# A change to a kernel

A Trainium2 kernel in raw Bass for eight cores. Each change is traced through the code before it is run; then its result is given, and at the end why.

## The inputs

From the reference program:

~~~python
kernel_name = 'mk_seq_preln_d1_jaxref_1024_9df861'
~~~

The reference program's inputs, by name, type and shape, before any split over the cores:

~~~text
L0_attn_x: float32 [4, 4096, 1024]
L0_attn_W_qkv: float32 [3072, 1024]
L0_attn_conv_w: float32 [3072, 1, 4]
L0_attn_W_z: float32 [1024, 1024]
L0_attn_W_b: float32 [16, 1024]
L0_attn_W_a: float32 [16, 1024]
L0_attn_dt_bias: float32 [16]
L0_attn_A_log: float32 [16]
L0_attn_W_out: float32 [1024, 1024]
L0_ffn_G1_R: float32 [1, 32, 4, 32]
L0_ffn_G2_R: float32 [4, 16, 1, 16]
L0_ffn_G1_I: float32 [1, 32, 4, 32]
L0_ffn_G2_I: float32 [4, 16, 1, 16]
L0_ffn_bias_real: float32 [512]
L0_ffn_bias_imag: float32 [512]
~~~

## The kernel

This version passes the check below. Parts that the changes do not touch are left out, as marked.

~~~python
import numpy as np
import contextlib
import concourse.bass as bass
import concourse.mybir as mybir
F32 = mybir.dt.float32
BF16 = mybir.dt.bfloat16
AF = mybir.ActivationFunctionType
ALU = mybir.AluOpType
H, HD, D, CDIM = 16, 64, 1024, 3072
TT = 512
SPLIT = 5
MASKNEG = -57344.0
NW, NB, NK, NR = 6, 6, 3, 4
def host_prep(inputs):
# ... lines 15 to 34 left out
    prow[:, 0] = np.where(isa > 0, dtb[hh], 0.0)
    prow[:, 1] = np.where(isa > 0, alog[hh], 0.0)
    sel = np.zeros((128, 128), np.float32)
    mask32 = np.zeros((128, 32), np.float32)
    for q in range(128):
        if r[q] < 16:
# ... lines 41 to 46 stand in the diff
            bones32[par * 64:(par + 1) * 64, cc, 2 * cc + par] = 1.0
    bones = np.kron(np.eye(2, dtype=np.float32), np.ones((64, 64), np.float32))
    stc = np.zeros((73, 512), np.float32)
    stc[0:3] = 1.0
    stc[9:] = np.tile(np.repeat(np.eye(64, dtype=np.float32), 2, axis=1), (1, 4))
    mvc = np.zeros((73, 2, 512), np.float32)
    mvc[3:6, 0] = -1.0
# ... lines 54 to 75 stand in the diff
    for core in range(8):
        b, half = core // 2, core % 2
        m = dict(common)
        m["x"] = np.ascontiguousarray(x[b])
        m["half"] = np.array([[half]], np.int32)
        in_maps.append(m)
    return in_maps
K_, V_, Q_, Z_ = 8, 16, 0, 24
class Plan:
# ... lines 85 to 125 left out
        self.bank = {}
    def own(self, u):
        return self.npre <= u < self.nt
    def o(self, u):
        return u - self.npre
# ... lines 131 to 142 left out
def build_program():
    nc = bass.Bass("TRN2", target_bir_lowering=False)
    es = contextlib.ExitStack()
    def din(name, shape):
        return nc.dram_tensor(name, list(shape), F32, kind="ExternalInput").ap()
    def dint(name, shape, dt):
        return nc.dram_tensor(name, list(shape), dt, kind="Internal").ap()
    d_x = din("x", [8 * TT, D])
    d_half = nc.dram_tensor("half", [1, 1], mybir.dt.int32, kind="ExternalInput").ap()
    d_w = din("wcat", [32, 128, 1024])
    d_wout = din("woutd", [128, 8192])
    d_wab = din("wab", [128, 256])
    d_cw = din("cw", [128, 96])
# ... lines 156 to 161 stand in the diff
    d_i128 = din("i128", [128, 128])
# ... lines 163 to 170 stand in the diff
    escr = dint("escr", [SPLIT, 16, 4, 128], BF16)
    sb = lambda name, shape, dt=BF16: es.enter_context(nc.sbuf_tensor(name, shape, dt))[:]
    wout = sb("s_wout", [128, 8, 1024])
    wbig = sb("s_wbig", [128, 8, 1024])
# ... lines 175 to 192 left out
    rr = sb("s_rr", [128, 1024], F32)
    st = [sb(f"s_st{i}", [73, TT]) for i in range(2)]
    mv = [sb(f"s_mv{i}", [73, 1024]) for i in range(2)]
    S_f = sb("s_S", [128, 8, 64], F32)
    S_0 = sb("s_S0", [128, 8, 64])
    Sx = [sb(f"s_Sx{i}", [128, 3, 64], F32) for i in range(2)]
    Sb = [sb(f"s_Sb{i}", [128, 3, 64]) for i in range(2)]
    xa = [sb(f"s_xa{i}", [128, D], F32) for i in range(2)]
    x2 = [sb(f"s_x2{i}", [128, D], F32) for i in range(4)]
# ... lines 202 to 205 left out
    gA = sb("s_gA", [128, 256], F32)
# ... lines 207 to 211 left out
    gam = [sb(f"s_gam{i}", [128, 32], F32) for i in range(2)]
    gcol = sb("s_gcol", [128, 1], F32)
# ... lines 214 to 216 left out
    wab = sb("s_wab", [128, 8, 32])
# ... lines 218 to 223 stand in the diff
    bones32 = sb("s_bones32", [128, 8, 32])
    i128f = sb("s_i128f", [128, 128], F32)
# ... lines 226 to 235 stand in the diff
    pA = es.enter_context(nc.psum_tensor("pA", [128, 1024], F32))[:]
    pO = es.enter_context(nc.psum_tensor("pO", [128, 512], F32))[:]
    sems = {}
    def sem(name):
        if name not in sems:
            sems[name] = es.enter_context(nc.semaphore(name))
        return sems[name]
# ... lines 243 to 251 left out
    def tensor_program(p):
        pe = nc.tensor
        NPRE, NOWN, NT = p.npre, p.nown, p.nt
# ... lines 255 to 257 left out
        def ring(key, name, val):
            k = ring_at[0] % 4
            ring_at[0] += 1
            p.bank[key] = k
            if ring_free[k]:
                pe.wait_ge(sem(ring_free[k][0]), ring_free[k][1])
            ring_free[k] = (name, val)
            return pR[k]
# ... lines 266 to 269 left out
        def first_turn(m):
            pe.wait_ge(sem("v_norm"), m + 1)
# ... lines 272 to 274 left out
            for dc in range(8):
                ins = pe.transpose(out=pb[:, chunk(dc)], in_=lnx[m % 2][:, chunk(dc)], identity=i128b)
            ins.then_inc(sem("pe_first"), 1)
        def proj(u, cc):
            i = p.wpos[(u, cc)]
            pe.wait_ge(sem(p.wload[i][0]), p.wload[i][1])
            if p.own_halo(u, cc):
                if cc == 0:
                    pe.wait_ge(sem("g_lhalo"), 1)
                ps = ring(("halo", cc), "v_ownhalo", cc + 1)
                for dc in range(8):
                    ins = pe.matmul(ps[:, 0:4], wr[i % NW][:, chunk(dc)], lhalo[:, dc, :],
                                    start=(dc == 0), stop=(dc == 7))
                ins.then_inc(sem("pe_ownhalo"), 1)
            if cc >= Z_:
                ps = ring((u, cc), "a_z", 8 * p.o(u) + cc - Z_ + 1)
            else:
                ps = ring((u, cc), *p.evac[(u, cc)])
            for dc in range(8):
                ins = pe.matmul(ps, wr[i % NW][:, chunk(dc)], lnxT[u % 2][:, dc, :],
                                start=(dc == 0), stop=(dc == 7))
            ins.then_inc(sem("pe_proj"), 1)
        def conv(u, cc):
# ... lines 298 to 304 left out
            ps = ring(("conv", u, cc), "a_silu", i + 1)
            for tap in range(4):
                ins = pe.matmul(ps, dg[:, cc, chunk(tap)], pre[:, i % NB, tap:tap + 512],
                                start=(tap == 0), stop=(tap == 3))
            ins.then_inc(sem("pe_conv"), 1)
        def ksum(u, j):
# ... lines 311 to 316 left out
            for c in range(4):
                ins = pe.matmul(pG[32 * c:32 * c + 32, 256:384], bones32[:, j, :],
# ... lines 319 to 321 left out
        def gates_ab(u):
# ... lines 323 to 328 left out
                pe.wait_ge(sem("v_gam"), u)
            for ab in range(2):
                for dc in range(8):
                    for c in range(4):
                        ins = pe.matmul(pG[32 * c:32 * c + 16, 128 * ab:128 * ab + 128],
# ... lines 334 to 337 left out
            pe.wait_ge(sem("a_ek"), u + 1)
            pe.wait_ge(sem("v_rhs"), u + 1)
# ... lines 340 to 343 left out
            pe.matmul(pG[:, 0:32], sel, rhs32, start=True, stop=True).then_inc(sem("pe_gturn"), 1)
        def decay(u, i):
# ... lines 346 to 350 left out
            for c in range(4):
                ins = pe.matmul(pA[:, c * 256:(c + 1) * 256], st[k % 2][:, chunk(c)], m4[:, c],
                                start=(c % 2 == 0), stop=(c % 2 == 1))
            ins.then_inc(sem("pe_decay"), 1)
        def qk(u, i):
# ... lines 356 to 358 left out
            for c in range(4):
                for par in range(2):
                    rows = slice(par * 64, par * 64 + 64)
                    ins = pe.matmul(pA[:, par * 512 + c * 128:par * 512 + (c + 1) * 128],
# ... lines 363 to 380 stand in the diff
            ins.then_inc(sem("pe_state"), 1)
        def attend(u, i):
            k, a = 8 * p.o(u) + i, 8 * u + i
            pe.wait_ge(sem("v_p"), k + 1)
# ... lines 385 to 391 stand in the diff
                              vt[a % NR][:, c, par * 64:par * 64 + 64],
                              dsb[k % 2][:, par * 512 + c * 128:par * 512 + (c + 1) * 128],
                              start=(c == 0), stop=False, tile_position=(0, par * 64))
            for c in range(4):
                for par in range(2):
                    rows = slice(par * 64, par * 64 + 64)
                    s_in = S_0[rows, i, :] if c == 0 else Sb[k % 2][rows, c - 1, :]
                    ins = pe.matmul(pO[rows, chunk(c)], s_in, eb[rows, i, chunk(c)],
                                    start=False, stop=(c == 3),
                                    tile_position=(par * 64, par * 64))
            ins.then_inc(sem("pe_attend"), 1)
        def sums(u, k):
# ... lines 404 to 410 left out
            for e in range(2):
                pe.matmul(pA[:, e * 512:(e + 1) * 512], bones, osq[e], start=True, stop=False)
                ins = pe.matmul(pA[:, e * 512:(e + 1) * 512], bonesq, qsq[:, e, :],
                                start=False, stop=True)
            ins.then_inc(sem("pe_ss"), 1)
        def out_part(u, c, hf, ps, a, b):
            for cc in range(a, b):
                if c == 0 and hf == 0 and cc % 2 == 0:
                    pe.wait_ge(sem("v_gated"), 4 * p.o(u) + cc // 2 + 1)
                ins = pe.matmul(ps, og[:, cc, chunk(c)], wout[:, cc, hf * 512:(hf + 1) * 512],
                                start=(cc == 0), stop=(cc == 7))
            if b == 8:
                ins.then_inc(sem("pe_out"), 1)
        def out_bank(u, c, hf):
            if p.o(u) == 0 and c == 0 and hf == 0:
                pe.wait_ge(sem("c_wout"), 16)
            return ring(("out", u, c, hf), "v_x2", 8 * p.o(u) + 2 * c + hf + 1)
# ... lines 428 to 438 stand in the diff
                    ins = pe.matmul(ps, ln2T[n % 2][:, dk, :], wbig[:, dk, hf * 512:(hf + 1) * 512],
                                    start=(dk == 0), stop=(dk == 7))
                ins.then_inc(sem("pe_ffn"), 1)
        for m in range(4):
            first_turn(m)
        for u in range(NT):
# ... lines 445 to 466 stand in the diff
                state(late, 6)
                qk(late, 7)
# ... lines 469 to 489 stand in the diff
            ksum(u, 5)
            if late is not None:
                sums(late, 3)
            if not p.own(u):
                proj(u, V_)
                ksum(u, 6)
                proj(u, V_ + 1)
                ksum(u, 7)
                conv(u, V_)
                proj(u, V_ + 2)
                conv(u, V_ + 1)
                gates_turn(u)
# ... lines 502 to 558 left out
        for c, hf, ps in parts:
# ... lines 560 to 564 left out
        for c, hf, ps in parts:
# ... lines 566 to 569 left out
        for c, hf, ps in parts:
# ... lines 571 to 577 left out
    def scalar_program(p):
        act = nc.scalar
        NPRE, NOWN, NT = p.npre, p.nown, p.nt
        def rstd(bn, done, val):
            act.activation(out=bn[:, :, 14:15], in_=bn[:, :, 13:14], func=AF.Ln,
                           bias=EPS5).then_inc(sem(done), 1)
# ... lines 584 to 638 left out
        def silu_q(u, j):
# ... lines 640 to 645 left out
            act.activation(out=qp[:, k % NR, :], in_=pR[p.bank[("conv", u, Q_ + j)]],
                           func=AF.Silu).then_inc(sem("a_silu"), 1)
        def silu_z(u, j):
            k = 8 * p.o(u) + j
            act.wait_ge(sem("pe_proj"), p.wpos[(u, Z_ + j)] + 1)
            if k >= NR:
# ... lines 652 to 657 stand in the diff
                act.wait_ge(sem("c_prow"), 16)
            else:
                act.wait_ge(sem("pe_gturn"), u)
            act.activation(out=gx[:, 0:128], in_=pG[:, 0:128], func=AF.Exp, bias=prow[:, 0:1])
            act.activation(out=gx[:, 128:256], in_=pG[:, 128:256], func=AF.Exp,
                           scale=-1.0).then_inc(sem("a_gab"), 1)
            act.wait_ge(sem("a_gab"), u + 1)
            act.activation(out=gx, in_=gx, func=AF.Ln, bias=ONE).then_inc(sem("a_gln"), 1)
        def gates_last(u):
# ... lines 667 to 673 stand in the diff
                        act.wait_ge(sem(f"ekeep{c}"), 16 * p.o(u))
                act.activation(out=gEA, in_=gA[:, 0:128], func=AF.Exp).then_inc(sem("a_ea"), 1)
        def gates_k(u):
            act.wait_ge(sem("pe_ksum"), 8 * u + 8)
            act.wait_ge(sem("v_cum"), u + 1)
            act.activation(out=gx[:, 0:128], in_=pG[:, 256:384], func=AF.Ln,
# ... lines 680 to 686 stand in the diff
            if k >= 2:
                act.wait_ge(sem("pe_attend"), k - 1)
            act.activation(out=dsb[k % 2].rearrange("p (r c t) -> p c r t", r=2, c=4),
                           in_=pA.rearrange("p (c r t) -> p c r t", c=4, r=2),
                           func=AF.Exp).then_inc(sem("a_dexp"), 1)
        def square(u, i):
            k = 8 * p.o(u) + i
            act.wait_ge(sem("pe_attend"), k + 1)
            if k >= 2:
                act.wait_ge(sem("pe_ss"), k // 2)
            act.activation(out=osq[k % 2], in_=pO, func=AF.Square).then_inc(sem("a_osq"), 1)
# ... lines 698 to 704 left out
        def norms(u, k):
            g = 4 * p.o(u) + k
# ... lines 707 to 712 stand in the diff
            act.activation(out=rr, in_=rr, func=AF.Exp, scale=-0.5).then_inc(sem("a_r"), 1)
# ... lines 714 to 723 left out
        act.activation(out=prow[:, 3:4], in_=prow[:, 1:2], func=AF.Exp).then_inc(sem("a_coef"), 1)
        for u in range(NT):
            late = u - 1 if p.own(u - 1) else None
            m = 4 * (u + 1)
            gates_ab(u)
            if late is not None:
                norms(late, 2)
# ... lines 731 to 751 stand in the diff
                norms(late, 3)
# ... lines 753 to 758 stand in the diff
                pre_copy(u, V_ + 3)
# ... lines 760 to 806 left out
            ln2_rstd1(u, c)
# ... lines 808 to 814 stand in the diff
                return
            bn = bnA[:, m % 2, :]
            dve.wait_ge(sem(p.xsem(m)[0]), p.xsem(m)[1])
            if m >= 2:
                dve.wait_ge(sem("v_norm"), m - 1)
# ... lines 820 to 832 left out
                              op1=ALU.mult).then_inc(sem("v_norm"), 1)
        def diag(n):
            while built[0] < min(n, len(p.diags)):
                cc = p.diags[built[0]]
                if built[0] == 0:
                    dve.wait_ge(sem("c_i128f"), 16)
                    dve.wait_ge(sem("c_cw"), 16)
                dve.tensor_tensor(out=dg[:, cc, :].rearrange("p (a b) -> p a b", a=4),
                                  in0=i128f[:, None, :].broadcast_to([128, 4, 128]),
                                  in1=cw[:, cc, :, None].broadcast_to([128, 4, 128]),
                                  op=ALU.mult).then_inc(sem("v_diag"), 1)
                built[0] += 1
# ... lines 845 to 876 left out
        def pre_copy(u, cc):
# ... lines 878 to 882 left out
            dve.tensor_copy(out=pre[:, i % NB, 3:515],
                            in_=pR[p.bank[(u, cc)]]).then_inc(sem("v_pre"), 1)
        def own_halo(u, cc):
            if not p.own_halo(u, cc):
                return
# ... lines 888 to 921 stand in the diff
            dve.tensor_tensor(out=tmpA, in0=src, in1=dst[:, 0, :],
# ... lines 923 to 926 left out
            dve.tensor_tensor(out=tmpA, in0=tmpA, in1=dst[:, 1, :],
# ... lines 928 to 933 stand in the diff
                dve.wait_ge(sem("v_coef"), 1)
            dve.tensor_scalar(out=gx[:, 0:128], in0=gx[:, 0:128], scalar1=prow[:, 2:3],
                              scalar2=None, op0=ALU.mult).then_inc(sem("v_g"), 1)
            dve.wait_ge(sem("v_g"), u + 1)
            if u > 0:
                dve.wait_ge(sem("a_ek"), u)
                dve.wait_ge(sem("v_at"), u)
# ... lines 941 to 953 stand in the diff
                if o > 0:
                    dve.wait_ge(sem("akeep"), 16 * o)
                    dve.wait_ge(sem("v_tsplit"), 5 * o)
                split3(gA[:, 0:128], a3[0], "v_asplit", 5 * o)
        def gates_k(u):
            dve.wait_ge(sem("a_gk"), u + 1)
            dve.wait_ge(sem("v_cum"), u + 1)
            dve.scalar_tensor_tensor(out=gx[:, 0:128], in0=gx[:, 0:128], scalar=0.5, op0=ALU.mult,
                                     in1=gx[:, 128:256], op1=ALU.add).then_inc(sem("v_lnk"), 1)
# ... lines 963 to 965 left out
            dve.tensor_tensor(out=gA[:, 128:256], in0=gA[:, 0:128], in1=gx[:, 0:128],
                              op=ALU.add).then_inc(sem("v_at"), 1)
            if p.own(u):
# ... lines 969 to 973 left out
                split3(gA[:, 128:256], a3[1], "v_tsplit", 5 * o)
# ... lines 975 to 981 stand in the diff
        def kscale(u, i):
            a = 8 * u + i
            dve.wait_ge(sem(f"kturn{a % NR}"), 16 * (a // NR + 1))
            dve.wait_ge(sem("v_gam"), u + 1)
            k4 = kt[a % NR].rearrange("p c (r d) -> p c r d", r=2)
            e3 = ekT[u % 2].rearrange("p (c h) -> p c h", c=4)[:, :, 2 * i:2 * i + 2, None]
            dve.tensor_tensor(out=k4, in0=k4, in1=e3.broadcast_to([128, 4, 2, 64]),
                              op=ALU.mult).then_inc(sem("v_kt"), 1)
        def qtil(u, k):
            g = 4 * p.o(u) + k
            dve.wait_ge(sem("a_silu"), p.silu(u, Q_ + 2 * k + 1))
            for par in range(2):
                dve.wait_ge(sem(f"eb{par}{k // 2}"), 16 * (p.o(u) + 1))
            s = 2 * g % NR
            dve.tensor_tensor(out=eb[:, 2 * k:2 * k + 2, :], in0=qp[:, s:s + 2, :],
                              in1=eb[:, 2 * k:2 * k + 2, :], op=ALU.mult).then_inc(sem("v_qt"), 1)
        def scores(u, i):
            k = 8 * p.o(u) + i
            dve.wait_ge(sem("pe_qk"), k + 1)
            dve.wait_ge(sem("g_select"), k + 1)
# ... lines 1002 to 1030 stand in the diff
            dve.wait_ge(sem("a_z"), k + 1)
            if p.o(u) > 0:
                dve.wait_ge(sem("pe_out"), 8 * p.o(u))
                dve.wait_ge(sem("v_gated"), 4 * p.o(u) - 4 + i // 2 + 1)
            dve.tensor_tensor(out=og[:, i, :], in0=pO, in1=zp[k % NR],
                              op=ALU.mult).then_inc(sem("v_og"), 1)
        def gate_norm(u, k):
            g = 4 * p.o(u) + k
            dve.wait_ge(sem("a_r"), 2 * g + 2)
            dve.wait_ge(sem("v_og"), 2 * g + 2)
            o2 = og[:, 2 * k:2 * k + 2, :]
            dve.tensor_tensor(out=o2, in0=o2, in1=rr.rearrange("p (a b) -> p a b", a=2),
                              op=ALU.mult).then_inc(sem("v_gated"), 1)
        def add_out(u, c):
# ... lines 1045 to 1049 left out
            for hf in range(2):
# ... lines 1051 to 1055 left out
                ins = dve.bn_stats(out=bn[:, 6 * hf:6 * hf + 6], in_=half)
# ... lines 1057 to 1074 left out
        def add_ffn(u, c):
            n = 4 * p.o(u) + c
            dve.wait_ge(sem("v_bias"), n + 1)
            for hf in range(2):
                half = x2[c][:, hf * 512:(hf + 1) * 512]
                dve.wait_ge(sem("pe_ffn"), 2 * n + hf + 1)
                dve.tensor_tensor(out=half, in0=pR[p.bank[("ffn", u, c, hf)]], in1=half,
                                  op=ALU.add).then_inc(sem("v_y"), 1)
        for val, col in ((1e-5, 0), (1.0, 1), (1e-6, 2), (6.4e-11, 3)):
# ... lines 1084 to 1091 left out
        ln1_stats(2)
        ln1_norm(1)
# ... lines 1094 to 1104 stand in the diff
            def kpair(j):
                pre_copy(u, K_ + j)
# ... lines 1107 to 1116 stand in the diff
                kscale(late, 7)
# ... lines 1118 to 1146 stand in the diff
            ln1_stats(m)
            ln1_stats(m + 1)
            halo_out(u, K_ + 6)
            if not p.own(u):
                halo_in(u, V_)
                pre_copy(u, V_)
                ln1_norm(m)
# ... lines 1154 to 1159 stand in the diff
                diag(14)
                gates_out(u)
                kscale(u, 0)
                kscale(u, 1)
# ... lines 1164 to 1189 stand in the diff
                halo_in(u, V_ + a)
                pre_copy(u, V_ + a)
                own_halo(u, Q_ + a)
                diag(16 + 2 * k + 2 if NPRE else 8 + 4 * k + 5)
# ... lines 1194 to 1203 left out
                if k in (1, 2):
                    ln1_norm(m + 2 * k - 2)
                    ln1_norm(m + 2 * k - 1)
                    if late is not None:
# ... lines 1208 to 1214 stand in the diff
                if k > 0:
# ... lines 1216 to 1220 left out
                diag(16 + 2 * k + 3 if NPRE else 8 + 4 * k + 6)
# ... lines 1222 to 1228 stand in the diff
                if k > 0:
                    gate_z(u, a - 2)
                if k == 0 and late is not None:
# ... lines 1232 to 1238 stand in the diff
                if k == 0 and late is not None:
# ... lines 1240 to 1276 left out
    def gpsimd_program(p):
        pool = nc.gpsimd
        NPRE, NOWN, NT = p.npre, p.nown, p.nt
        def const(name, out, in_):
            pool.dma_start(out=out, in_=in_).then_inc(sem(name), 16)
# ... lines 1282 to 1305 left out
                pool.wait_ge(sem("pe_attend"), 8 * o - 4 + 4 * h)
# ... lines 1307 to 1333 left out
        def select(u, i):
# ... lines 1335 to 1337 left out
            pool.affine_select(out=d3, in_=d3, pattern=[[0, 8], [1, 128]], compare_op=ALU.is_ge,
# ... lines 1339 to 1351 stand in the diff
        zero_reg = pool.to_reg(0.0)
        pool.wait_ge(sem("v_init"), 1)
        pool.wait_ge(sem("x2"), 16)
        for i in range(1, NW):
            w_load(-1, i)
        const("c_bones", bones, d_bones)
        const("c_bonesq", bonesq, d_bonesq)
        for u in range(NT):
# ... lines 1360 to 1373 left out
            if p.own(u):
# ... lines 1375 to 1387 stand in the diff
            if late is not None:
                state_copy(late, 6)
            w_load(u, K_ + 6)
            w_load(u, K_ + 7)
            if late is not None:
                state_copy(late, 7)
            if p.own(u):
                eb_load(u, 1)
            if u == max(NPRE - 1, 0):
                const("c_bias", biasb, d_bias.broadcast_to([128, 1024]))
# ... lines 1398 to 1405 stand in the diff
            for k in range(4):
# ... lines 1407 to 1430 left out
    def sync_program(p):
        sp = nc.sync
        NPRE, NOWN, NT = p.npre, p.nown, p.nt
        def const(name, out, in_):
            sp.dma_start(out=out, in_=in_).then_inc(sem(name), 16)
# ... lines 1436 to 1439 left out
                sp.wait_ge(sem("v_norm"), (m - 4 if m in (4, 5) else m - 2) + 1)
# ... lines 1441 to 1461 left out
            sp.wait_ge(sem("v_norm"), m + 1)
# ... lines 1463 to 1469 left out
        def k_turn(u, i):
            a = 8 * u + i
            sp.wait_ge(sem("a_silu"), p.silu(u, K_ + i))
            if a >= NR:
                sp.wait_ge(sem("pe_state"), a - NR + 1)
            sp.dma_start_transpose(out=kt[a % NR], in_=kp[:, i, :]).then_inc(sem(f"kturn{a % NR}"), 16)
        def v_turn(u, i):
            a = 8 * u + i
            sp.wait_ge(sem("a_silu"), p.silu(u, V_ + i))
            if a >= NR:
                k = a - NR - 8 * NPRE
                if k >= 0:
                    sp.wait_ge(sem("pe_attend"), k + 1)
                else:
                    sp.wait_ge(sem("pe_state"), a - NR + 1)
            sp.dma_start_transpose(out=vt[a % NR], in_=vp[a % 2]).then_inc(sem(f"vturn{a % NR}"), 16)
        def xr_load(u, c):
# ... lines 1487 to 1494 stand in the diff
            sp.wait_ge(sem("v_norm2"), n + 1)
            if n >= 2:
                sp.wait_ge(sem("pe_ffn"), 2 * n - 2)
            sp.dma_start_transpose(out=ln2T[n % 2], in_=ln2[n % 2]).then_inc(sem(f"x2turn{n % 2}"), 16)
        def y_store(u, c):
            n = 4 * p.o(u) + c
            sp.wait_ge(sem("v_y"), 2 * n + 2)
            sp.dma_start(out=y[n * 128:(n + 1) * 128, :], in_=x2[c]).then_inc(sem(f"yout{c}"), 16)
        x_load(1)
        const("c_i128f", i128f, d_i128)
        const("c_cw", cw.rearrange("p a b -> p (a b)"), d_cw)
        x_load(2)
        const("c_prow", prow[:, 0:2], d_prow)
# ... lines 1508 to 1521 stand in the diff
            weights(u, K_)
# ... lines 1523 to 1613 left out
    for core in range(8):
# ... lines 1615 to 1620 left out
~~~

## The check

Each version is built for the chip and then run in the instruction-level simulator with its race detector on. The run must end, and the outputs must be finite and agree with the reference within bounds. A version can fail by a data race, a semaphore race, a deadlock, NaN or inf, wrong values, a read of memory that it has not written, or a refusal by the build. The simulator fills memory that was never written with NaN and refuses most reads of bytes that still belong to an earlier tile. The race detector takes semaphore waits and drains, with what follows from them, as order. Queue order serves between TensorE's matmuls and transposes, except in the row-tile case below; on another engine it does not order a compute instruction's write after an earlier compute instruction's read, whatever the distance. It also counts as data races, when nothing orders them, two engines on one PSUM bank and 32-partition quadrant, reads included; two matmuls from different row tiles of one tiling mode into one bank and quadrant; and two Pool instructions in which different Q7 cores both read or both write the same 16 partitions, the cores being counted from each operand's start partition. A wait on an engine's compute instruction covers its earlier compute instructions. Most reads of SBUF or PSUM bytes last written under another tensor's name are refused, padding included.

## Change 1, to the kernel above

~~~diff
--- before.py
+++ after.py
@@ -41,6 +41,10 @@
             par = r[q] % 2
             sel[q, par * 64:(par + 1) * 64] = 1.0
             mask32[q, (q // 32) * 8 + r[q] // 2] = 1.0
+    sufm = np.zeros((128, 128), np.float32)
+    for q in range(128):
+        for c in range(q // 32 + 1):
+            sufm[q, 32 * c + r[q]] = 1.0
     bones32 = np.zeros((128, 8, 32), np.float32)
     for cc in range(8):
         for par in range(2):
@@ -54,22 +58,27 @@
     mvc[6:9, 1] = -1.0
     mvc[9:] = np.tile(np.where(np.arange(128)[None, :] < 2 * np.arange(64)[:, None],
                                np.float32(MASKNEG), np.float32(0.0)), (1, 4))[:, None, :]
-    def t1(G1):
-        g = np.transpose(G1[0], (2, 1, 0)).reshape(4, 8, 4, 32)
-        return np.repeat(g, 16, axis=1).transpose(1, 0, 2, 3).reshape(128, 512)
-    def t2(G2):
-        g = np.transpose(G2[:, :, 0, :], (2, 0, 1)).reshape(16, 64)
-        return np.tile(g, (8, 1))
+    def g1cols(R, I):
+        out = np.zeros((2, 4, 8, 2, 4, 2, 32), np.float32)
+        for k, G in enumerate((R, I)):
+            g = np.transpose(G[0], (1, 2, 0)).reshape(4, 4, 8, 32).transpose(0, 2, 1, 3)
+            for h in range(2):
+                out[k, :, :, h, :, h ^ k, :] = g
+        return out.reshape(64, 512)
+    def g2rows(R, I):
+        return np.concatenate([np.repeat(np.transpose(G[:, :, 0, :], (0, 1, 2)).reshape(4, 256), 8, axis=0)
+                               for G in (R, I)], 0)
     common = dict(
         wcat=wcat, woutd=wout, wab=wab, cw=cw, prow=prow,
-        sel=sel, mask32=mask32,
+        sel=sel, mask32=mask32, sufm=sufm,
         bones=bones, bonesq=bones * 0.004096,
         bones32=bones32.reshape(128, 256),
         i128=np.eye(128, dtype=np.float32),
         stc=stc, mvc=mvc.reshape(73, 1024),
         biasri=np.concatenate([br, bi]).reshape(1, 1024),
-        t1r=t1(f("L0_ffn_G1_R")), t2r=t2(f("L0_ffn_G2_R")),
-        t1i=t1(f("L0_ffn_G1_I")), t2i=t2(f("L0_ffn_G2_I")),
+        g1=g1cols(f("L0_ffn_G1_R"), f("L0_ffn_G1_I")),
+        g2=g2rows(f("L0_ffn_G2_R"), f("L0_ffn_G2_I")),
+        gsel=np.tile(np.eye(8, dtype=np.float32), (8, 1)),
     )
     common = {k: np.ascontiguousarray(v, dtype=np.float32) for k, v in common.items()}
     in_maps = []
@@ -156,6 +165,7 @@
     d_prow = din("prow", [128, 2])
     d_sel = din("sel", [128, 128])
     d_mask32 = din("mask32", [128, 32])
+    d_sufm = din("sufm", [128, 128])
     d_bones = din("bones", [128, 128])
     d_bonesq = din("bonesq", [128, 128])
     d_bones32 = din("bones32", [128, 256])
@@ -163,8 +173,9 @@
     d_stc = din("stc", [73, 512])
     d_mvc = din("mvc", [73, 1024])
     d_bias = din("biasri", [1, 1024])
-    d_t1 = [din("t1r", [128, 512]), din("t1i", [128, 512])]
-    d_t2 = [din("t2r", [128, 64]), din("t2i", [128, 64])]
+    d_g1 = din("g1", [64, 512])
+    d_g2 = din("g2", [64, 256])
+    d_gsel = din("gsel", [64, 8])
     y = nc.dram_tensor("y", [SPLIT * TT, D], F32, kind="ExternalOutput").ap()
     wscr = dint("wscr", [32, 128, 1024], BF16)
     ascr = dint("ascr", [SPLIT, 2, 4, 32, 3, 128], BF16)
@@ -218,6 +229,8 @@
     cw = sb("s_cw", [128, 24, 4], F32)
     prow = sb("s_prow", [128, 4], F32)
     sel = sb("s_sel", [128, 128], F32)
+    sufm = sb("s_sufm", [128, 128], F32)
+    gsuf = sb("s_gsuf", [128, 1], F32)
     mask32 = sb("s_mask32", [128, 32], F32)
     bones = sb("s_bones", [128, 128])
     bonesq = sb("s_bonesq", [128, 128])
@@ -226,10 +239,8 @@
     i128b = sb("s_i128b", [128, 128])
     biasb = sb("s_biasb", [128, 1024])
     cst = sb("s_cst", [128, 4], F32)
-    ft1 = [x2[2][:, 0:512], x2[2][:, 512:1024]]
-    ft2 = [x2[3][:, 0:64], x2[3][:, 64:128]]
-    facc = x2[3][:, 512:1024]
-    ftmp = x2[0][:, 0:512]
+    fg1, fg2, fsel = rr[0:64, 0:512], rr[0:64, 512:768], rr[0:64, 768:776]
+    fl = [x2[i][0:64, :].rearrange("p (e d g) -> p e d g", e=8, d=8) for i in range(2)]
     pRG = es.enter_context(nc.psum_tensor("pRG", [128, 2048], F32))[:]
     pR = [pRG[:, 512 * i:512 * i + 512] for i in range(4)]
     pG = es.enter_context(nc.psum_tensor("pG", [128, 512], F32))[:]
@@ -363,18 +374,24 @@
                                     kp[rows, i, chunk(c)], qp[rows, k % NR, chunk(c)],
                                     start=True, stop=True, tile_position=(par * 64, 0))
             ins.then_inc(sem("pe_qk"), 1)
+        def suffix(u):
+            pe.wait_ge(sem("v_cum"), u + 1)
+            if u == 0:
+                pe.wait_ge(sem("c_sufm"), 16)
+            pe.matmul(pG[:, 32:33], sufm, gA[:, 127:128], start=True, stop=True
+                      ).then_inc(sem("pe_suffix"), 1)
         def state(u, i):
-            a = 8 * u + i
+            a, k = 8 * u + i, 8 * p.o(u) + i
             pe.wait_ge(sem(f"vturn{a % NR}"), 16 * (a // NR + 1))
             pe.wait_ge(sem("v_kt"), a + 1)
-            if a > 0:
-                if i > 0 and p.own(u) or i == 0 and p.own(u - 1):
-                    pe.wait_ge(sem("v_og"), a - 8 * NPRE)
-                else:
-                    pe.wait_ge(sem("v_chain"), 4 * a)
+            if k > 0:
+                pe.wait_ge(sem("v_og"), k)
+            elif i == 0 and u > 0:
+                pe.wait_ge(sem("v_tile"), 2 * u)
             for c in range(4):
+                col = c if p.own(u) else i
                 for par in range(2):
-                    ins = pe.matmul(pO[par * 64:par * 64 + 64, c * 64:(c + 1) * 64],
+                    ins = pe.matmul(pO[par * 64:par * 64 + 64, col * 64:(col + 1) * 64],
                                     kt[a % NR][:, c, par * 64:par * 64 + 64],
                                     vt[a % NR][:, c, par * 64:par * 64 + 64],
                                     start=(c == 0), stop=(c == 3), tile_position=(0, par * 64))
@@ -385,7 +402,7 @@
             pe.wait_ge(sem("v_qt"), k // 2 + 1)
             pe.wait_ge(sem("v_sb"), k + 1)
             if u > 0:
-                pe.wait_ge(sem("g_s0"), (8 if NPRE else 0) + k - 8 + 1)
+                pe.wait_ge(sem("g_s0"), max((1 if NPRE else 0) + k - 7, 1))
             for c in range(4):
                 for par in range(2):
                     pe.matmul(pO[par * 64:par * 64 + 64, chunk(c)],
@@ -428,11 +445,18 @@
         def outproj(u, c):
             for hf in range(2):
                 out_part(u, c, hf, out_bank(u, c, hf), 0, 8)
+        def unfold(e):
+            if e == 0:
+                pe.wait_ge(sem("v_factor"), 3)
+            ps = ring(("unfold", e), "v_unfold" if e % 2 == 0 else "a_unfold", e // 2 + 1)
+            pe.matmul(ps, fl[e // 8][:, e % 8].rearrange("p d g -> p (d g)"), fg1,
+                      start=True, stop=True).then_inc(sem("pe_unfold"), 1)
         def ffn(u, c):
             n = 4 * p.o(u) + c
             pe.wait_ge(sem(f"x2turn{n % 2}"), 16 * (n // 2 + 1))
             if n == 0:
-                pe.wait_ge(sem("v_unfold"), 72)
+                pe.wait_ge(sem("v_unfold"), 8)
+                pe.wait_ge(sem("a_unfold"), 8)
             for hf in range(2):
                 ps = ring(("ffn", u, c, hf), "v_y", 2 * n + hf + 1)
                 for dk in range(8):
@@ -445,22 +469,36 @@
             late = u - 1 if p.own(u - 1) else None
             gates_ab(u)
             proj(u, K_)
+            if u == 0:
+                unfold(0)
+                unfold(1)
             if late is not None:
                 sums(late, 2)
                 decay(late, 6)
             proj(u, K_ + 1)
+            if u == 0:
+                unfold(2)
+                unfold(3)
             if late is not None:
                 decay(late, 7)
             elif u > 0:
                 state(u - 1, 5)
             conv(u, K_)
             proj(u, K_ + 2)
+            if u == 0:
+                unfold(4)
+                unfold(5)
             conv(u, K_ + 1)
             if late is not None:
                 qk(late, 6)
             elif u > 0:
                 state(u - 1, 6)
             proj(u, K_ + 3)
+            if u == 0:
+                unfold(6)
+                unfold(7)
+            if not p.own(u):
+                suffix(u)
             conv(u, K_ + 2)
             ksum(u, 0)
             if late is not None:
@@ -469,21 +507,33 @@
             elif u > 0:
                 state(u - 1, 7)
             proj(u, K_ + 4)
+            if u == 0:
+                unfold(8)
+                unfold(9)
             conv(u, K_ + 3)
             ksum(u, 1)
             if late is not None:
                 attend(late, 6)
             proj(u, K_ + 5)
+            if u == 0:
+                unfold(10)
+                unfold(11)
             conv(u, K_ + 4)
             ksum(u, 2)
             if late is not None:
                 state(late, 7)
             proj(u, K_ + 6)
+            if u == 0:
+                unfold(12)
+                unfold(13)
             conv(u, K_ + 5)
             ksum(u, 3)
             if late is not None:
                 attend(late, 7)
             proj(u, K_ + 7)
+            if u == 0:
+                unfold(14)
+                unfold(15)
             conv(u, K_ + 6)
             ksum(u, 4)
             conv(u, K_ + 7)
@@ -652,6 +702,11 @@
                 act.wait_ge(sem("v_og"), k - NR + 1)
             act.activation(out=zp[k % NR], in_=pR[p.bank[(u, Z_ + j)]],
                            func=AF.Silu).then_inc(sem("a_z"), 1)
+        def unfold(e):
+            act.wait_ge(sem("pe_unfold"), e + 1)
+            act.copy(out=wbig.rearrange("p r (f e) -> p e r f", e=16)[:, e],
+                     in_=pR[p.bank[("unfold", e)]].rearrange("p (r f) -> p r f", r=8)
+                     ).then_inc(sem("a_unfold"), 1)
         def gates_ab(u):
             act.wait_ge(sem("pe_gab"), u + 1)
             if u == 0:
@@ -667,7 +722,14 @@
             act.wait_ge(sem("v_cum"), u + 1)
             if u > 0:
                 act.wait_ge(sem("v_rhs"), u)
-            act.activation(out=gcol, in_=gA[:, 127:128], func=AF.Exp).then_inc(sem("a_gcol"), 1)
+            if not p.own(u):
+                act.wait_ge(sem("pe_suffix"), u + 1)
+                if u > 0:
+                    act.wait_ge(sem("a_ek"), u)
+                act.copy(out=gsuf, in_=pG[:, 32:33]).then_inc(sem("a_suffix"), 1)
+                act.wait_ge(sem("a_suffix"), u + 1)
+            act.activation(out=gcol, in_=gA[:, 127:128] if p.own(u) else gsuf,
+                           func=AF.Exp).then_inc(sem("a_gcol"), 1)
             if p.own(u):
                 if p.o(u) > 0:
                     for c in range(4):
@@ -680,7 +742,7 @@
                            bias=EPS6).then_inc(sem("a_gk"), 1)
             act.wait_ge(sem("v_at"), u + 1)
             act.activation(out=gEK, in_=gA[:, 128:256], func=AF.Exp, scale=-1.0,
-                           bias=gA[:, 127:128]).then_inc(sem("a_ek"), 1)
+                           bias=gA[:, 127:128] if p.own(u) else gsuf).then_inc(sem("a_ek"), 1)
         def decay(u, i):
             k = 8 * p.o(u) + i
             act.wait_ge(sem("pe_decay"), k + 1)
@@ -707,6 +769,8 @@
             act.wait_ge(sem("pe_ss"), g + 1)
             if g > 0:
                 act.wait_ge(sem("v_gated"), g)
+            else:
+                act.wait_ge(sem("pe_unfold"), 16)
             act.activation(out=rr, in_=pA, func=AF.Ln, scale=1.0 / 64,
                            bias=EPS11).then_inc(sem("a_r"), 1)
             act.wait_ge(sem("a_r"), 2 * g + 1)
@@ -731,21 +795,38 @@
                 decay(late, 6)
                 decay(late, 7)
                 q_squares(late, 3)
-            gates_last(u)
+            if p.own(u):
+                gates_last(u)
+            if u == 0:
+                unfold(1)
             pre_copy(u, K_ + 1)
+            if u == 0:
+                unfold(3)
             silu_k(u, 0)
+            if u == 0:
+                unfold(5)
             silu_k(u, 1)
             pre_copy(u, K_ + 3)
+            if u == 0:
+                unfold(7)
             silu_k(u, 2)
             if late is not None:
                 square(late, 6)
+            if u == 0:
+                unfold(9)
             silu_k(u, 3)
             pre_copy(u, K_ + 5)
+            if u == 0:
+                unfold(11)
             silu_k(u, 4)
+            if u == 0:
+                unfold(13)
             silu_k(u, 5)
             if late is not None:
                 square(late, 7)
             pre_copy(u, K_ + 7)
+            if u == 0:
+                unfold(15)
             silu_k(u, 6)
             silu_k(u, 7)
             if late is not None:
@@ -753,6 +834,7 @@
             if not p.own(u):
                 ln1_rstd(m)
                 pre_copy(u, V_ + 1)
+                gates_last(u)
                 gates_k(u)
                 silu_v(u, 0)
                 silu_v(u, 1)
@@ -808,7 +890,6 @@
     def vector_program(p):
         dve = nc.vector
         NPRE, NOWN, NT = p.npre, p.nown, p.nt
-        unfolded = [0]
         built = [0]
         def ln1_stats(m):
             if m >= 4 * NT:
@@ -888,34 +969,24 @@
             dve.wait_ge(sem("pe_ownhalo"), cc + 1)
             dve.tensor_copy(out=pre[:, p.dpos[(u, cc)] % NB, 0:3],
                             in_=pR[p.bank[("halo", cc)]][:, 1:4]).then_inc(sem("v_ownhalo"), 1)
-        def unfold(n):
-            for i in range(unfolded[0], min(72, unfolded[0] + n)):
-                k, rc, r = i // 36, i // 9 % 4, i % 9
-                c = (r + 1) // 2
-                if i == 0:
-                    for name in ("c_t1r", "c_t1i", "c_t2r", "c_t2i"):
-                        dve.wait_ge(sem(name), 16)
-                    dve.wait_ge(sem("v_norm"), 4)
-                else:
-                    dve.wait_ge(sem("v_unfold"), i)
-                if r < 7 and (r == 0 or r % 2 == 1):
-                    ins = dve.tensor_tensor(
-                        out=(facc if c == 0 else ftmp).rearrange("p (b e) -> p b e", b=32),
-                        in0=ft1[k][:, rc * 128 + c * 32:rc * 128 + (c + 1) * 32, None]
-                        .broadcast_to([128, 32, 16]),
-                        in1=ft2[k][:, None, c * 16:(c + 1) * 16].broadcast_to([128, 32, 16]),
-                        op=ALU.mult)
-                elif r < 7:
-                    ins = dve.tensor_tensor(out=facc, in0=facc, in1=ftmp, op=ALU.add)
-                elif r == 7:
-                    ins = dve.tensor_copy(out=wbig[:, rc, 512 * k:512 * k + 512], in_=facc)
-                elif k == 0:
-                    ins = dve.tensor_copy(out=wbig[:, 4 + rc, 512:1024], in_=facc)
-                else:
-                    ins = dve.tensor_scalar(out=wbig[:, 4 + rc, 0:512], in0=facc, scalar1=-1.0,
-                                            scalar2=None, op0=ALU.mult)
-                ins.then_inc(sem("v_unfold"), 1)
-            unfolded[0] += n
+        def factors():
+            for name in ("c_g1", "c_g2", "c_gsel"):
+                dve.wait_ge(sem(name), 16)
+            g4 = fg1.rearrange("p (h r f b) -> p h r f b", h=2, r=4, f=2)[:, 1, :, 0, :]
+            dve.tensor_scalar(out=g4, in0=g4, scalar1=-1.0, scalar2=None,
+                              op0=ALU.mult).then_inc(sem("v_factor"), 1)
+            for i in range(2):
+                dve.tensor_tensor(
+                    out=fl[i],
+                    in0=fg2[:, i * 128:(i + 1) * 128].rearrange("p (e g) -> p e g", e=8)[:, :, None, :]
+                    .broadcast_to([64, 8, 8, 16]),
+                    in1=fsel[:, None, :, None].broadcast_to([64, 8, 8, 16]),
+                    op=ALU.mult).then_inc(sem("v_factor"), 1)
+        def unfold(e):
+            dve.wait_ge(sem("pe_unfold"), e + 1)
+            dve.tensor_copy(out=wbig.rearrange("p r (f e) -> p e r f", e=16)[:, e],
+                            in_=pR[p.bank[("unfold", e)]].rearrange("p (r f) -> p r f", r=8)
+                            ).then_inc(sem("v_unfold"), 1)
         def split3(src, dst, done, val):
             dve.tensor_copy(out=dst[:, 0, :], in_=src).then_inc(sem(done), 1)
             dve.wait_ge(sem(done), val + 1)
@@ -928,6 +999,14 @@
                               op=ALU.subtract).then_inc(sem(done), 1)
             dve.wait_ge(sem(done), val + 4)
             dve.tensor_copy(out=dst[:, 2, :], in_=tmpA).then_inc(sem(done), 1)
+        def gates_rhs(u):
+            dve.wait_ge(sem("a_gcol"), u + 1)
+            if u == 0:
+                dve.wait_ge(sem("c_mask32"), 16)
+            else:
+                dve.wait_ge(sem("pe_gturn"), u)
+            dve.tensor_scalar(out=rhs32, in0=mask32, scalar1=gcol, scalar2=None,
+                              op0=ALU.mult).then_inc(sem("v_rhs"), 1)
         def gates_cum(u):
             dve.wait_ge(sem("a_gln"), u + 1)
             if u == 0:
@@ -941,13 +1020,6 @@
             dve.tensor_tensor_scan(out=gA[:, 0:128], data0=ONE.broadcast_to([128, 128]),
                                    data1=gx[:, 0:128], initial=0.0, op0=ALU.mult,
                                    op1=ALU.add).then_inc(sem("v_cum"), 1)
-            dve.wait_ge(sem("a_gcol"), u + 1)
-            if u == 0:
-                dve.wait_ge(sem("c_mask32"), 16)
-            else:
-                dve.wait_ge(sem("pe_gturn"), u)
-            dve.tensor_scalar(out=rhs32, in0=mask32, scalar1=gcol, scalar2=None,
-                              op0=ALU.mult).then_inc(sem("v_rhs"), 1)
             if p.own(u):
                 o = p.o(u)
                 dve.wait_ge(sem("v_cum"), u + 1)
@@ -975,7 +1047,10 @@
         def gates_out(u):
             dve.wait_ge(sem("pe_gturn"), u + 1)
             if u >= 2:
-                dve.wait_ge(sem("v_chain"), 32 * (u - 1))
+                if p.own(u - 2):
+                    dve.wait_ge(sem("v_chain"), 32 * (p.o(u) - 1))
+                else:
+                    dve.wait_ge(sem("v_tile"), 2 * (u - 1))
             dve.tensor_copy(out=ekT[u % 2].rearrange("p (c h) -> p c h", c=4),
                             in_=pG[:, 384:512].rearrange("p (c r) -> p c r", c=4)[:, :, 0:16])
             dve.tensor_copy(out=gam[u % 2], in_=pG[:, 0:32]).then_inc(sem("v_gam"), 1)
@@ -1002,29 +1077,40 @@
             dve.tensor_tensor(out=dsb[k % 2], in0=pA, in1=dsb[k % 2],
                               op=ALU.mult).then_inc(sem("v_p"), 1)
         def chain(u, i):
-            a, k = 8 * u + i, 8 * p.o(u) + i
-            dve.wait_ge(sem("pe_state"), a + 1)
+            k = 8 * p.o(u) + i
+            dve.wait_ge(sem("pe_state"), 8 * u + i + 1)
             dve.wait_ge(sem("v_gam"), u + 1)
-            if a >= 8 and k >= 0:
-                dve.wait_ge(sem("g_s0"), (8 if NPRE else 0) + k - 7)
+            if u > 0:
+                dve.wait_ge(sem("g_s0"), max((1 if NPRE else 0) + k - 7, 1))
             if k >= 2:
                 dve.wait_ge(sem("v_sb"), k - 1)
-            if a > 0:
-                dve.wait_ge(sem("v_chain"), 4 * a)
+            if k > 0:
+                dve.wait_ge(sem("v_chain"), 4 * k)
+            elif NPRE:
+                dve.wait_ge(sem("v_tile"), 2 * NPRE)
             for c in range(4):
                 if c > 0:
-                    dve.wait_ge(sem("v_chain"), 4 * a + c)
+                    dve.wait_ge(sem("v_chain"), 4 * k + c)
                 dve.scalar_tensor_tensor(
-                    out=S_f[:, i, :] if c == 3 else Sx[a % 2][:, c, :],
-                    in0=S_f[:, i, :] if c == 0 else Sx[a % 2][:, c - 1, :],
+                    out=S_f[:, i, :] if c == 3 else Sx[k % 2][:, c, :],
+                    in0=S_f[:, i, :] if c == 0 else Sx[k % 2][:, c - 1, :],
                     scalar=gam[u % 2][:, 8 * c + i:8 * c + i + 1],
                     in1=pO[:, c * 64:(c + 1) * 64], op0=ALU.mult,
                     op1=ALU.add).then_inc(sem("v_chain"), 1)
-            if p.own(u):
-                dve.wait_ge(sem("v_chain"), 4 * a + 3)
-                if k >= 2:
-                    dve.wait_ge(sem("pe_attend"), k - 1)
-                dve.tensor_copy(out=Sb[k % 2], in_=Sx[a % 2]).then_inc(sem("v_sb"), 1)
+            dve.wait_ge(sem("v_chain"), 4 * k + 3)
+            if k >= 2:
+                dve.wait_ge(sem("pe_attend"), k - 1)
+            dve.tensor_copy(out=Sb[k % 2], in_=Sx[k % 2]).then_inc(sem("v_sb"), 1)
+        def chain_tile(u):
+            dve.wait_ge(sem("pe_state"), 8 * u + 8)
+            dve.wait_ge(sem("v_gam"), u + 1)
+            if u > 0:
+                dve.wait_ge(sem("v_tile"), 2 * u)
+            dve.tensor_tensor(out=S_f, in0=S_f, in1=gam[u % 2][:, 0:8, None].broadcast_to([128, 8, 64]),
+                              op=ALU.mult).then_inc(sem("v_tile"), 1)
+            dve.wait_ge(sem("v_tile"), 2 * u + 1)
+            dve.tensor_tensor(out=S_f, in0=pO.rearrange("p (a b) -> p a b", a=8), in1=S_f,
+                              op=ALU.add).then_inc(sem("v_tile"), 1)
         def gate_z(u, i):
             k = 8 * p.o(u) + i
             dve.wait_ge(sem("a_osq"), k + 1)
@@ -1094,11 +1180,12 @@
         ln1_stats(3)
         ln1_norm(2)
         ln1_norm(3)
+        diag(2)
+        factors()
         diag(3)
         dve.wait_ge(sem("a_coef"), 1)
         dve.tensor_scalar(out=prow[:, 2:3], in0=prow[:, 3:4], scalar1=-1.0, scalar2=None,
                           op0=ALU.mult).then_inc(sem("v_coef"), 1)
-        rate = 7 if NPRE == 0 else 4
         for u in range(NT):
             late = u - 1 if p.own(u - 1) else None
             m = 4 * (u + 1)
@@ -1107,10 +1194,13 @@
                 diag(j + 4)
             halo_in(u, K_)
             kpair(0)
+            if u == 0:
+                unfold(0)
             gates_cum(u)
+            if p.own(u):
+                gates_rhs(u)
             if u > 0 and not p.own(u - 1):
                 kscale(u - 1, 7)
-                chain(u - 1, 5)
             if late is not None:
                 gate_norm(late, 2)
                 kscale(late, 6)
@@ -1118,29 +1208,34 @@
                 qtil(late, 3)
             halo_in(u, K_ + 2)
             kpair(2)
+            if u == 0:
+                unfold(2)
+                unfold(4)
             halo_out(u, K_)
             if late is not None:
                 scores(late, 6)
-            elif u > 0:
-                chain(u - 1, 6)
             halo_in(u, K_ + 4)
-            unfold(rate)
             if late is not None:
                 chain(late, 6)
                 scores(late, 7)
             elif u > 0:
-                chain(u - 1, 7)
+                chain_tile(u - 1)
             kpair(4)
+            if u == 0:
+                unfold(6)
+                unfold(8)
             halo_out(u, K_ + 2)
-            unfold(rate)
             if late is not None:
                 gate_z(late, 6)
             halo_in(u, K_ + 6)
             if late is not None:
                 chain(late, 7)
             kpair(6)
+            if u == 0:
+                unfold(10)
+                unfold(12)
+                unfold(14)
             halo_out(u, K_ + 4)
-            unfold(rate)
             if late is not None:
                 gate_z(late, 7)
             diag(10)
@@ -1154,6 +1249,7 @@
                 ln1_norm(m + 1)
                 diag(12)
                 halo_in(u, V_ + 2)
+                gates_rhs(u)
                 gates_k(u)
                 pre_copy(u, V_ + 2)
                 halo_out(u, V_)
@@ -1164,26 +1260,20 @@
                 halo_in(u, V_ + 4)
                 pre_copy(u, V_ + 4)
                 halo_out(u, V_ + 2)
-                chain(u, 0)
                 ln1_stats(m + 2)
                 ln1_stats(m + 3)
                 kscale(u, 2)
                 kscale(u, 3)
                 diag(16)
                 halo_in(u, V_ + 6)
-                chain(u, 1)
                 pre_copy(u, V_ + 6)
                 halo_out(u, V_ + 4)
                 kscale(u, 4)
-                chain(u, 2)
                 ln1_norm(m + 2)
                 ln1_norm(m + 3)
                 kscale(u, 5)
-                chain(u, 3)
                 kscale(u, 6)
-                chain(u, 4)
                 halo_out(u, V_ + 6)
-                unfold(rate)
                 continue
             for k in range(4):
                 a, b = 2 * k, 2 * k + 1
@@ -1208,7 +1298,6 @@
                         ln2_norm(late, 2 * k - 2)
                         ln2_norm(late, 2 * k - 1)
                 halo_out(u, V_ + a)
-                unfold(rate)
                 halo_in(u, V_ + b)
                 if k == 0:
                     gates_out(u)
@@ -1222,7 +1311,6 @@
                 if k > 0:
                     chain(u, a - 2)
                     scores(u, b - 2)
-                unfold(rate)
                 if k == 0 and late is not None:
                     add_out(late, 1)
                 halo_out(u, V_ + b)
@@ -1232,7 +1320,6 @@
                     add_out(late, 2)
                 if k >= 2 and late is not None:
                     add_ffn(late, 2 * k - 4)
-                unfold(rate)
                 if k > 0:
                     chain(u, b - 2)
                     gate_z(u, b - 2)
@@ -1339,13 +1426,15 @@
                                fill=zero_reg, base=0, channel_multiplier=-1
                                ).then_inc(sem("g_select"), 1)
         def state_copy(u, i):
-            if u == NT - 1 or u < NPRE - 1:
+            if u == NT - 1:
                 return
-            a, k = 8 * u + i, 8 * p.o(u) + i
-            pool.wait_ge(sem("v_chain"), 4 * a + 4)
-            if k >= 0:
-                pool.wait_ge(sem("pe_attend"), k + 1)
+            k = 8 * p.o(u) + i
+            pool.wait_ge(sem("v_chain"), 4 * k + 4)
+            pool.wait_ge(sem("pe_attend"), k + 1)
             pool.tensor_copy(out=S_0[:, i, :], in_=S_f[:, i, :]).then_inc(sem("g_s0"), 1)
+        def state_first():
+            pool.wait_ge(sem("v_tile"), 2 * NPRE)
+            pool.tensor_copy(out=S_0, in_=S_f).then_inc(sem("g_s0"), 1)
         const("c_wab", wab.rearrange("p a b -> p (a b)"), d_wab)
         w_load(-1, 0)
         const("c_bones32", bones32.rearrange("p a b -> p (a b)"), d_bones32)
@@ -1375,13 +1464,10 @@
                 a_keep(u)
             w_load(u, K_ + 1)
             w_load(u, K_ + 2)
-            if u > 0 and late is None:
-                state_copy(u - 1, 5)
-                state_copy(u - 1, 6)
             w_load(u, K_ + 3)
             w_load(u, K_ + 4)
-            if u > 0 and late is None:
-                state_copy(u - 1, 7)
+            if u == NPRE > 0:
+                state_first()
             if p.own(u):
                 eb_load(u, 0)
             w_load(u, K_ + 5)
@@ -1398,8 +1484,6 @@
             if not p.own(u):
                 for i in range(8):
                     w_load(u, V_ + i)
-                    if i >= 3:
-                        state_copy(u, i - 3)
                 if u == NPRE - 1:
                     const("c_wout", wout.rearrange("p a b -> p (a b)"), d_wout)
                 continue
@@ -1487,8 +1571,10 @@
             o = p.o(u)
             if o > 0:
                 sp.wait_ge(sem(f"yout{c}"), 16 * o)
+            elif c < 2:
+                sp.wait_ge(sem("pe_unfold"), 16)
             else:
-                sp.wait_ge(sem("v_unfold"), 72)
+                sp.wait_ge(sem("v_norm"), c + 1)
             sp.dma_start(out=x2[c], in_=xrow(4 * u + c)).then_inc(sem(f"x2load{c}"), 16)
         def x2_turn(u, c):
             n = 4 * p.o(u) + c
@@ -1508,14 +1594,15 @@
         x_load(3)
         const("c_sel", sel, d_sel)
         const("c_mask32", mask32, d_mask32)
+        if NPRE:
+            const("c_sufm", sufm, d_sufm)
         w_keep(0)
         w_keep(1)
         x_load(4)
         x_load(5)
-        const("c_t1r", ft1[0], d_t1[0])
-        const("c_t1i", ft1[1], d_t1[1])
-        const("c_t2r", ft2[0], d_t2[0])
-        const("c_t2i", ft2[1], d_t2[1])
+        const("c_g1", fg1, d_g1)
+        const("c_g2", fg2, d_g2)
+        const("c_gsel", fsel, d_gsel)
         for u in range(NT):
             late = u - 1 if p.own(u - 1) else None
             m = 4 * (u + 1)
~~~

### Trace

1. Hunks in diff order.
 - Host: adds `sufm`, `g1cols`, `g2rows`, `gsel`; drops t1/t2. DRAM: `d_sufm`, `d_g1` [64,512], `d_g2` [64,256], `d_gsel` [64,8].
 - SBUF: new `s_sufm`, `s_gsuf`. `fg1`, `fg2`, `fsel` live in `rr[0:64]`; `fl[0..1]` live in `x2[0..1]`, rows 0-63. Old `ft1`, `ft2`, `facc`, `ftmp` are gone.
 - PE: `suffix` writes `pG[:, 32:33]` and increments `pe_suffix`. `state` puts pre-tile heads in column `i` of `pO`. The `attend` g_s0 count changes. `unfold` adds 16 matmuls through the ring, and `ffn` waits for 8 and 8.
 - ACT: `unfold` for odd e. `gates_last` copies `pG[:, 32:33]` to `gsuf` and moves after `pre_copy(u, V_ + 1)` on pre tiles. `norms` waits for `pe_unfold`.
 - DVE: `factors`, `unfold` for even e, `gates_rhs`, `gates_out` wait, `chain`, `chain_tile`. The old unfold is removed.
 - Pool: `state_first`. SP: new x2-load waits and new constants.

2. Shapes of the factor path. `fl[i]` is 8·8·16 = 1024 elements, all of x2. `fl[e // 8][:, e % 8]` gives [64,128] and `fg1` gives [64,512], so the product is [128,512], one bank. The copy takes r=8 by f=64 into `wbig` with `(f e)`, f=64, e=16: 8·64 per e. Both operands are fp32, and PSUM is read by ACT and DVE only. These are legal.

3. Unfold counts. `v_unfold` reaches 8 for even e and `a_unfold` reaches 8 for odd e. The ring value `e // 2 + 1` matches both: e=0 gives v=1, e=7 gives a=4, e=15 gives a=8. `ffn` waits for both 8s. Each `pR` bank is released by its own evacuation through `ring_free`, so no bank clash appears there.

4. Deadlock in the mixed order? PE at u=0 runs proj K, unfold 0, 1; proj K+1, unfold 2, 3. DVE runs kpair(0), unfold(0), gates_cum, then kpair(2). ACT runs unfold(1), pre_copy(K+1), unfold(3). proj K+1 is the fourth ring use. unfold 2 is the fifth and reuses the bank of K, freed by DVE. unfold 3 reuses unfold 0's bank, also freed by DVE. K+2 reuses unfold 1's bank, freed by ACT. No cycle shows in these trips. The last pair, e=14 and 15, is consumed after kpair(6) and after pre_copy(K+7), in PE order.

5. Pre-tile `state`. Groups i=0..7 are each complete (c=0..3) before the next starts, so `start` on column i clears bits of finished groups only; data stays. The two `par` outputs lie in quadrants 0-1 and 2-3. `i == 0 and u > 0` waits for `v_tile` 2u, and `chain_tile(u-1)` brings it to 2u after waiting for `pe_state` 8u. The first own tile waits for `v_tile` 2·NPRE. This part is ordered.

6. g_s0. `state_first` increments once, and each own `state_copy` once more. For k=0, `max(1 + 0 - 7, 1)` = 1; for k=8 it is 2, that is, first plus copy 0. With NPRE=0, k=8 gives 1. The counts agree.

7. Does `factors` write x2 safely? It writes `fl[0]`, `fl[1]` = `x2[0]`, `x2[1]` after waits for `c_g1`, `c_g2`, `c_gsel` only. The removed unfold had `dve.wait_ge(sem("v_norm"), 4)` before writing `ftmp = x2[0]`. The first x tiles seem to use four buffers: the x load's wait is `m - 4 if m in (4, 5) else m - 2`, so tiles 0 and 1 are replaced by 4 and 5 while 2 and 3 sit elsewhere, presumably in x2. The buffer choice is in lines left out. The old kernel loaded `ft1`, `ft2` into `x2[2]`, `x2[3]` after waiting at most for `v_norm` 2 in printed code, which suggests tiles 2 and 3 are in `x2[0]`, `x2[1]`; the new `v_norm` `c + 1` wait for c=2, 3 hints at the other placement.

8. If they are in `x2[0..1]`, `ln1_norm(2)` and `ln1_norm(3)` read them on DVE just before `diag(2)` and `factors()`, and nothing waits for `v_norm` 4. The check says that DVE queue order does not order a write after an earlier read, so that would be a race. It stays probable, since the placement is not printed.

9. `rr`: the first `norms` writes it after `pe_unfold` 16, which follows `v_factor` 3 and all reads of `fg1`, `fg2`, `fsel`. Ordered. x2 loads for c<2 also wait for `pe_unfold` 16.

10. `suffix` on `pG`. PE waits for `v_cum` u+1, which follows `a_gln` and hence ACT's reads of `pG[:, 0:256]`. The write is safe, and it precedes `ksum(u, 0)`, so its bit clear falls before that accumulation.

11. Is the read of `pG[:, 32:33]` alone on its bank? `pG` is [128,512] fp32, exactly one 2 KiB bank. `ksum(u, j)` writes `pG[32*c:32*c+32, 256:384]` for c=0..3, so all four quadrants. The Trainium skill's PSUM page says two engines may not be on one bank and quadrant together, disjoint columns included, and the check counts an unordered pair as a race.

12. Waits in front of the ACT copy on a pre tile: `v_cum` u+1, `v_rhs` u, `pe_suffix` u+1, `a_ek` u. PE order is suffix, ksum 0 to 5, `proj(u, V_)`, ksum 6, `proj(u, V_ + 1)`, ksum 7. `pre_copy(u, V_ + 1)` just before on ACT must wait for that projection to read its bank, which covers ksum 0-6 because a wait on a PE instruction covers earlier ones. `ksum(u, 7)` comes after that projection. The `pe_ksum` 8u+8 wait stands only in `gates_k`, after the copy.

13. Can the order run the other way, with ksum 7 waiting for the copy? `a_suffix` is waited for only by ACT. `a_gcol` reaches PE through `v_rhs` in `gates_turn`, after ksum 7. The ksum wait lines are left out, but they are unchanged, so they cannot name `a_suffix`; a square of head 7 follows `silu_k(u, 7)`, earlier than the copy. So ksum 7 and the copy are unordered for every pre tile of the program with NPRE > 0.

14. `gsuf` itself: rewritten after `a_ek` u, whose exp was its last reader. `gates_rhs` comes after `a_gcol`, and rhs32 waits for `pe_gturn` u. No cycle: ACT's gates_last needs `v_cum` and `pe_suffix` only, both earlier.

15. Ranking. The values and the counts hold where printed. The pG bank clash of the `gsuf` copy with `ksum(u, 7)` is the firmer fault; the lost `v_norm` 4 wait before the x2 writes is a probable second, possibly met earlier. Both are unordered accesses, so a data race is expected.

Verdict before the run: it fails with a data race (chance of passing: 9 in 100).

### Result

The version failed with a data race.

~~~text
RaceCondition: Single-core race (core 0)
WRITE(s_x20) without proper synchronization with prior op READ(s_x20) which is DVE instruction #23, but this WRITE is only synchronized with DVE instructions through #22.
Prior Instruction I-7580 : DVE TensorScalarPtr out=[dt.bfloat16@s_lnx0_set:[[1024, 128], [1, 1024]]] in=[dt.float32@s_x20_set:[[1024, 128], [1, 1024]], dt.float32@s_bnA_set+12:[[32, 128], [1, 1]], dt.float32@s_bnA_set+15:[[32, 128], [1, 1]]] op0=AluOpType.subtract reverse0=False op1=AluOpType.mult reverse1=False apply_transpose=False is_tensor_scalar_addr=False is_scalar_tensor_tensor=False is_tensor_tensor_scan=False negate_second_output=False  update:S[v_norm]++1
Current Instruction I-7592 : DVE TensorTensor out=[dt.float32@s_x20_set:[[1024, 64], [1, 1024]]] in=[dt.float32@s_rr_set+512:[[1024, 64], [16, 8], [0, 8], [1, 16]], dt.float32@s_rr_set+768:[[1024, 64], [0, 8], [1, 8], [0, 16]]] op=AluOpType.mult  update:S[v_factor]++1
~~~

## Why change 1 failed

Another version passed the same check. Against the failing version:

~~~diff
--- before.py
+++ after.py
@@ -240,7 +240,7 @@
     biasb = sb("s_biasb", [128, 1024])
     cst = sb("s_cst", [128, 4], F32)
     fg1, fg2, fsel = rr[0:64, 0:512], rr[0:64, 512:768], rr[0:64, 768:776]
-    fl = [x2[i][0:64, :].rearrange("p (e d g) -> p e d g", e=8, d=8) for i in range(2)]
+    fl = [x2[2 + i][0:64, :].rearrange("p (e d g) -> p e d g", e=8, d=8) for i in range(2)]
     pRG = es.enter_context(nc.psum_tensor("pRG", [128, 2048], F32))[:]
     pR = [pRG[:, 512 * i:512 * i + 512] for i in range(4)]
     pG = es.enter_context(nc.psum_tensor("pG", [128, 512], F32))[:]
@@ -497,8 +497,6 @@
             if u == 0:
                 unfold(6)
                 unfold(7)
-            if not p.own(u):
-                suffix(u)
             conv(u, K_ + 2)
             ksum(u, 0)
             if late is not None:
@@ -545,6 +543,7 @@
                 ksum(u, 6)
                 proj(u, V_ + 1)
                 ksum(u, 7)
+                suffix(u)
                 conv(u, V_)
                 proj(u, V_ + 2)
                 conv(u, V_ + 1)
@@ -1572,9 +1571,9 @@
             if o > 0:
                 sp.wait_ge(sem(f"yout{c}"), 16 * o)
             elif c < 2:
+                sp.wait_ge(sem("v_norm"), c + 3)
+            else:
                 sp.wait_ge(sem("pe_unfold"), 16)
-            else:
-                sp.wait_ge(sem("v_norm"), c + 1)
             sp.dma_start(out=x2[c], in_=xrow(4 * u + c)).then_inc(sem(f"x2load{c}"), 16)
         def x2_turn(u, c):
             n = 4 * p.o(u) + c
~~~

The message names VectorE instruction #23 reading `s_x20` into `s_lnx0` with `S[v_norm]++1`, and I-7592, a `factors` multiply, writing 64 rows of `s_x20`. The reader is `ln1_norm(2)`: an even tile goes to `lnx[m % 2]` 0, and a read by `ln1_norm(0)` would be covered, since SP issues `c_g1` behind `x_load(4)`, which by the printed wait stands behind `v_norm` 1. So x tile 2 sits in `x2[0]`, and `fl = [x2[i][0:64, :]...` places the first factor over it.

`factors` waits only for `c_g1`, `c_g2` and `c_gsel`; the removed unfold had `dve.wait_ge(sem("v_norm"), 4)` before it wrote `ftmp`, also `x2[0]`. The deciding rule is the check's: queue order on VectorE does not order a write after an earlier read, whatever the distance.

The repair moves the factors with `fl = [x2[2 + i]...`, and swaps the load waits to match: `c + 3` on `v_norm` for `x2[0]` and `x2[1]`, `pe_unfold` 16 for the other two. This removes the overlap, so it is a cure.

On a chip this pair is probably harmless: the Trainium skill's TensorE page calls VectorE strict FIFO, and `ln1_norm(3)`, two `diag` products and a `tensor_scalar` lie between. Not run.

The trace in hindsight. The forecast was right, but step 15 ranked the `pG` pair firmer; the reported fault is the x2 write of steps 7 and 8, called "a probable second". Step 8 had the mechanism, resting on a placement in left-out lines; the message settles that x tile 2 is in `x2[0]`.

One sentence of step 4 is false: "K+2 reuses unfold 1's bank". With no halo use, as that step counts, `conv(u, K_)` is the seventh ring use and takes that bank; K+2 is the eighth and takes K+1's.

Steps 11 to 13 are not run and partly rest on left-out `ksum` waits. The passing version puts `suffix(u)` after `ksum(u, 7)`, so `pe_suffix` covers it and that pair is absent.

Step 14 says that `gates_last` needs "`v_cum` and `pe_suffix` only"; it also waits for `v_rhs` u and `a_ek` u, as step 12 lists. Both counts come from the tile before, so its finding of no cycle stands.

To carry over. When a removed block takes a same-engine wait with it and new code reuses that block's buffer on VectorE, list the earlier readers of the buffer and find the wait that covers them; under this check, queue order does not.
